# A change to a kernel

A Trainium2 kernel in Tile. Each change is traced through the code before it is run; then its result is given, and at the end why.

## The inputs

The reference program's inputs, by name, type and shape:

~~~text
x: float32 [16, 256, 28, 28]
L0_conv_centroids1: float32 [256, 16, 9]
L0_conv_wsub1: float32 [256, 9, 256]
L0_conv_bn1_gamma: float32 [256]
L0_conv_bn1_beta: float32 [256]
L0_conv_bn1_mean: float32 [256]
L0_conv_bn1_var: float32 [256]
L0_conv_centroids2: float32 [256, 16, 9]
L0_conv_wsub2: float32 [256, 9, 256]
L0_conv_bn2_gamma: float32 [256]
L0_conv_bn2_beta: float32 [256]
L0_conv_bn2_mean: float32 [256]
L0_conv_bn2_var: float32 [256]
L0_conv_se_w1: float32 [256, 16]
L0_conv_se_b1: float32 [16]
L0_conv_se_w2: float32 [16, 256]
L0_conv_se_b2: float32 [256]
~~~

## The kernel

This version passes the check below.

~~~python
from contextlib import ExitStack
import concourse.bass as bass
import concourse.tile as tile
from concourse import mybir
from concourse.masks import make_block_diagonal
from concourse._compat import with_exitstack
F32 = mybir.dt.float32
AF = mybir.ActivationFunctionType
ALU = mybir.AluOpType
AX = mybir.AxisListType
PSUM = bass.MemoryType.PSUM
DRAM = bass.MemoryType.DRAM
P = 128
H = W = 28
HW = H * W
NPAD = (H + 2) * W
K = 16
NCH = 2
NRT = 128
NT = NRT // 4
NQ = NT // 4
NLT = NQ * 9 // 4
ROWS = 9 * NCH
GN_EPS = 1e-5
BN_EPS = 1e-5
S_MIN, S_MAX = 1e-26, 1e32
ONE = ROWS
MROW = ONE + 1
SUM = 9
PXT = ((0, 384), (384, 400))
MAXED = (0, 4)
REACH = 5.0
SHIFT = (0.0, 35.0)
def chan(rt, j):
    return rt + NRT * j
def prow(j, s):
    return 9 * j + 3 * (s % 3) + s // 3
def ctile(i, t):
    return (i + t) % 4
def places():
    first = [chan(rt, j) for m in MAXED for rt in range(16 * m, 16 * m + 16) for j in range(NCH)]
    return first + [c for c in range(NCH * NRT) if c not in first]
@with_exitstack
def kernel_body(
    ctx: ExitStack,
    tc: tile.TileContext,
    x: bass.AP,
    wd1: bass.AP,
    cw1: bass.AP,
    ws1: bass.AP,
    cent2: bass.AP,
    cw2: bass.AP,
    wsub2: bass.AP,
    sorting: bass.AP,
    nhalf: bass.AP,
    mones: bass.AP,
    consts: bass.AP,
    vec: bass.AP,
    se_w1: bass.AP,
    se_b1: bass.AP,
    se_w2: bass.AP,
    out: bass.AP,
):
    nc = tc.nc
    B, C, _ = x.shape
    NB = C // P
    RED = se_w1.shape[1]
    const = ctx.enter_context(tc.tile_pool(name="const", bufs=1))
    dram = ctx.enter_context(tc.tile_pool(name="dram", bufs=1, space=DRAM))
    drot = ctx.enter_context(tc.tile_pool(name="drot", bufs=3, space=DRAM))
    small = ctx.enter_context(tc.tile_pool(name="small", bufs=3))
    p_acc = ctx.enter_context(tc.tile_pool(name="p_acc", bufs=1, space=PSUM))
    p_ring = ctx.enter_context(tc.tile_pool(name="p_ring", bufs=1, space=PSUM))
    gmat = const.tile([P, P], F32, name="gmat")
    make_block_diagonal(nc, gmat, 8)
    ctx.enter_context(tc.manual_schedule())
    ring = [p_ring.tile([P, 2, 512], F32, name=f"pair{i}") for i in range(3)]
    turn = [0]
    def pair():
        turn[0] += 1
        return ring[turn[0] % 3]
    def bank():
        return pair()[:, 0]
    def spare():
        return ring[(turn[0] + 1) % 3][:, 1]
    def view(t, off, dims):
        return bass.AP(t.tensor, t.offset + off, [list(d) for d in dims])
    d_pat = [dram.tile([NRT * ROWS, HW], F32, name=f"pat{i}") for i in range(4)]
    nc.scalar.preload_act_table_set("natural_log_exp_and_others")
    xpool = ctx.enter_context(tc.tile_pool(name="xpool", bufs=2))
    xs = {}
    def load_x(b, xb):
        t = xpool.tile([P, NB, HW], F32, tag="xt", name="xt")
        nc.gpsimd.dma_start(t, xb.rearrange("(b p) n -> p b n", p=P))
        xs[b] = t
    load_x(0, x[0])
    pts = [const.tile([P, 4, 400], F32, name=f"pt{i}") for i in range(6)]
    for t in pts:
        nc.sync.dma_start(t[ONE::32], view(consts, 0, [[0, 4], [0, 4], [1, 400]]))
    def load(ap, name):
        t = const.tile(list(ap.shape), F32, name=name)
        nc.sync.dma_start(t, ap)
        return t
    vecs = load(vec, "vecs")
    nhalf_sb = load(nhalf, "nhalf_sb")
    mones_sb = const.tile([P, 2, 32], F32, name="mones_sb")
    nc.sync.dma_start(mones_sb, mones.rearrange("l p m -> p l m"))
    c2_sb = const.tile([P, NB, K * 9], F32, name="c2_sb")
    nc.sync.dma_start(c2_sb, cent2.rearrange("(b p) m -> p b m", p=P))
    hpool = ctx.enter_context(tc.tile_pool(name="hpool", bufs=1))
    sort_sb = hpool.tile([P, NB * HW], F32, tag="y", name="sort_sb")
    n_in = sorting.shape[1]
    nc.sync.dma_start(sort_sb[:, :n_in], sorting)
    ident, ranks = sort_sb[:, :P], sort_sb[:, P + 2 * C : n_in]
    earlier = sort_sb[:, P : P + 2 * C].rearrange("p (b c) -> p b c", b=NB)
    perm = sort_sb[:, n_in : n_in + NB * C].rearrange("p (b c) -> p b c", b=NB)
    wd = [load(wd1, "wd0"), const.tile([P, NT, 32], F32, name="wd1")]
    cw = [load(cw1, "cw0"), load(cw2, "cw1")]
    ws = [const.tile([P, NLT, C], F32, name=f"ws{l}") for l in range(2)]
    nc.gpsimd.memset(wd[1], 0.0)
    w1_sb = const.tile([P, NB, RED], F32, name="w1_sb")
    nc.sync.dma_start(w1_sb, se_w1.rearrange("(b p) r -> p b r", p=P))
    w2_sb = load(se_w2, "w2_sb")
    b1_sb = const.tile([RED, 1], F32, name="b1_sb")
    nc.sync.dma_start(b1_sb, se_b1.rearrange("(p o) -> p o", o=1))
    ims = [const.tile([P, NB, NPAD], F32, name=f"im{l}") for l in range(2)]
    sides = {dx: const.tile([P, NB, NPAD], F32, name=f"side{dx}") for dx in (0, 2)}
    def rows(t):
        return t.rearrange("p b (r w) -> p b r w", w=W)
    for t in ims + list(sides.values()):
        nc.vector.memset(rows(t)[:, :, 0 :: H + 1], 0.0)
    for dx, col in ((0, 0), (2, W - 1)):
        nc.vector.memset(rows(sides[dx])[:, :, 1 : H + 1, col : col + 1], 0.0)
    nc.vector.tensor_scalar_mul(gmat, gmat, 1.0 / 8.0)
    mhalf = const.tile([P, NB], F32, name="mhalf")
    nc.vector.memset(mhalf, -0.5)
    ones_sq = const.tile([P, P], F32, name="ones_sq")
    nc.vector.memset(ones_sq, 1.0)
    for t in ring:
        nc.vector.memset(t[:, :, 400:416], 1.0)
    mxs = [const.tile([P, 4, 32], F32, name=f"mx{i}") for i in range(2)]
    for t in mxs:
        nc.vector.memset(t, 0.0)
    totals = [const.tile([P, 13 * 8], F32, name=f"total{i}") for i in range(2)]
    for t in totals:
        nc.gpsimd.memset(t, 0.0)
    nb2_sb = const.tile([P, NB], F32, name="nb2_sb")
    nc.vector.tensor_scalar_mul(nb2_sb, vecs[:, :, 8], -1.0)
    def rsqrt(dst, src, eps, n):
        t = small.tile([P, n], F32, name="rs_t")
        nc.gpsimd.tensor_scalar(t, src, eps, None, op0=ALU.add)
        nc.gpsimd.tensor_tensor(dst, t, mhalf[:, :n], ALU.pow)
    bn = []
    def bn_setup():
        for l in range(2):
            ga, be, mu, va = (vecs[:, :, 4 * l + i] for i in range(4))
            sc = const.tile([P, NB], F32, name=f"bnsc{l}")
            sh = const.tile([P, NB], F32, name=f"bnsh{l}")
            rsqrt(sc, va, BN_EPS, NB)
            nc.vector.tensor_mul(sc, sc, ga)
            nc.vector.tensor_mul(sh, mu, sc)
            nc.vector.tensor_sub(sh, be, sh)
            bn.append((sc, sh))
    def scratch(n):
        return kpool.tile([P, 13, 64], F32, tag="k", name="scratch").rearrange("p i m -> p (i m)")[:, :n]
    def sort_channels():
        sc, sh = bn[0]
        key = small.tile([P, NB], F32, name="key")
        pos = scratch(NB * K * 9)
        nc.vector.tensor_scalar_max(pos, c2_sb.rearrange("p b m -> p (b m)"), 0.0)
        sums = small.tile([P, NB * K], F32, name="sums")
        nc.vector.tensor_reduce(sums, pos.rearrange("p (m s) -> p m s", s=9), axis=AX.X, op=ALU.add)
        nc.vector.tensor_reduce(key, sums.rearrange("p (b k) -> p b k", k=K), axis=AX.X, op=ALU.max)
        t = small.tile([P, NB], F32, name="key_t")
        nc.vector.tensor_scalar_mul(t, sc, -1.0)
        nc.vector.tensor_max(t, t, sc)
        nc.vector.scalar_tensor_tensor(t, t, REACH, sh, op0=ALU.mult, op1=ALU.add)
        nc.vector.tensor_mul(key, key, t)
        ps = bank()
        for b in range(NB):
            dg = scratch(P)
            nc.vector.tensor_scalar_mul(dg, ident, key[:, b : b + 1])
            nc.tensor.matmul(ps[:, b * P : (b + 1) * P], lhsT=ones_sq, rhs=dg, start=True, stop=True)
        row = tpool.tile([P, 832], F32, tag="z", name="row")[:, :C]
        nc.vector.tensor_copy(row, ps[:, :C])
        own = small.tile([P, NB], F32, name="key_own")
        rank = small.tile([P, NB], F32, name="rank")
        for b in range(NB):
            dg = scratch(P)
            nc.vector.tensor_mul(dg, row[:, b * P : (b + 1) * P], ident)
            nc.vector.tensor_reduce(own[:, b : b + 1], dg, axis=AX.X, op=ALU.add)
            gt = scratch(C)
            eq = scratch(C)
            nc.vector.tensor_scalar(gt, row, own[:, b : b + 1], None, op0=ALU.is_gt)
            nc.vector.tensor_scalar(eq, row, own[:, b : b + 1], None, op0=ALU.is_equal)
            nc.vector.tensor_mul(eq, eq, earlier[:, b])
            nc.vector.tensor_add(gt, gt, eq)
            nc.vector.tensor_reduce(rank[:, b : b + 1], gt, axis=AX.X, op=ALU.add)
            nc.vector.tensor_scalar(perm[:, b], ranks, rank[:, b : b + 1], None, op0=ALU.is_equal)
    def sort_bn():
        both = small.tile([P, NB, 2], F32, name="bn_both")
        for i in range(2):
            nc.vector.tensor_copy(both[:, :, i], bn[0][i])
        ps = bank()
        for v in range(NB):
            for b in range(NB):
                nc.tensor.matmul(
                    ps[:, 2 * v : 2 * v + 2], lhsT=perm[:, b, v * P : (v + 1) * P], rhs=both[:, b],
                    start=(b == 0), stop=(b == NB - 1),
                )
        for i in range(2):
            nc.vector.tensor_copy(bn[0][i], ps[:, i : 2 * NB : 2])
    PART = 384
    parts = {}
    def load_part(ap, i):
        t = tpool.tile([P, 832], F32, tag="z", name="part")[:, : NB * PART].rearrange("p (b m) -> p b m", b=NB)
        nc.sync.dma_start(t, ap[:, i * PART : (i + 1) * PART].rearrange("(b p) m -> p b m", p=P))
        parts[i] = t
    def sort_ws1(i):
        t = parts.pop(i)
        for j in range(PART // P):
            ps = bank()
            for b in range(NB):
                nc.tensor.matmul(
                    ps[:, :C], lhsT=t[:, b, j * P : (j + 1) * P], rhs=perm[:, b], start=(b == 0), stop=(b == NB - 1)
                )
            w = ws[0][:, i * PART // P + j]
            if j == 1:
                nc.vector.tensor_copy(w, ps[:, :C])
            else:
                nc.scalar.copy(w, ps[:, :C])
    d_c2 = [dram.tile([C, K * 9], F32, name=f"dc2{i}") for i in range(2)]
    d_ws2 = dram.tile([C, 9 * C], F32, name="dws2")
    def by_position(ps, rhs, m):
        for v in range(NB):
            for b in range(NB):
                nc.tensor.matmul(
                    ps[:, v, :m], lhsT=perm[:, b, v * P : (v + 1) * P], rhs=rhs[:, b], start=(b == 0), stop=(b == NB - 1)
                )
    def sort_c2():
        ps = pair()
        by_position(ps, c2_sb, K * 9)
        for i in range(2):
            t = scratch(NB * K * 9).rearrange("p (b m) -> p b m", b=NB)
            if i == 0:
                nc.scalar.copy(t, ps[:, :, : K * 9])
            else:
                nc.scalar.copy(
                    t.rearrange("p b (s k) -> p b s k", k=K), ps[:, :, : K * 9].rearrange("p b (k s) -> p b s k", s=9)
                )
            nc.scalar.dma_start(view(d_c2[i], 0, [[K * 9, P], [P * K * 9, NB], [1, K * 9]]), t)
    def sort_ws2(i):
        t = parts.pop(i)
        ps = pair()
        by_position(ps, t, PART)
        r = tpool.tile([P, 832], F32, tag="z", name="part")[:, : NB * PART].rearrange("p (b m) -> p b m", b=NB)
        nc.scalar.copy(r, ps[:, :, :PART])
        nc.scalar.dma_start(view(d_ws2, i * PART, [[9 * C, P], [P * 9 * C, NB], [1, PART]]), r)
    def place_wd2(j, s):
        m = K * 9
        nc.sync.dma_start(
            wd[1][prow(j, s) :: 32, :, K * j : K * j + K],
            view(d_c2[1], NRT * j * m + s * K, [[m, 4], [4 * m, NT], [1, K]]),
        )
    def place_cw2(c, t, j):
        i, m = (c - t) % 4, K * 9
        p = 32 * c + K * j
        nc.sync.dma_start(
            cw[1][p : p + K, t::4, K * j : K * j + 9],
            view(d_c2[0], (NRT * j + 4 * t + i) * m, [[9, K], [16 * m, NQ], [1, 9]]),
        )
    def place_ws2(i, t, j):
        p = 32 * i + 16 * t + 8 * j
        nc.sync.dma_start(
            ws[1][p : p + 8, : 2 * NQ],
            view(d_ws2, (NRT * j + 4 * t + i) * 9 * C, [[C, 8], [8 * 9 * C, 2 * NQ], [1, C]]),
        )
    def place_tail(i, j):
        nc.sync.dma_start(
            ws[1][32 * i + j : 32 * i + 32 : 2, 2 * NQ :],
            view(d_ws2, (NRT * j + i) * 9 * C + 8 * C, [[4 * 9 * C, 16], [64 * 9 * C, NQ // 4], [1, C]]),
        )
    squares = []
    def square_codes(l):
        wf = wd[l].rearrange("p t m -> p (t m)")
        for c0 in range(0, NT * 32, 384):
            n = min(384, NT * 32 - c0)
            sq = tpool.tile([P, 832], F32, tag="z", name="sq")[:, :n]
            nc.gpsimd.tensor_tensor(sq, wf[:, c0 : c0 + n], wf[:, c0 : c0 + n], ALU.mult)
            squares.append((c0, n, sq))
    def setup_codes(l):
        wf = wd[l].rearrange("p t m -> p (t m)")
        for c0, n, sq in squares:
            ps = bank()
            nc.tensor.matmul(ps[:, :n], lhsT=nhalf_sb, rhs=sq, start=True, stop=True)
            nc.vector.tensor_add(wf[:, c0 : c0 + n], wf[:, c0 : c0 + n], ps[:, :n])
        squares.clear()
        nc.vector.tensor_add(wd[l], wd[l], mones_sb[:, l].unsqueeze(1).to_broadcast([P, NT, 32]))
    tpool = ctx.enter_context(tc.tile_pool(name="tpool", bufs=3))
    epool = ctx.enter_context(tc.tile_pool(name="epool", bufs=2))
    npool = ctx.enter_context(tc.tile_pool(name="npool", bufs=2))
    kpool = ctx.enter_context(tc.tile_pool(name="kpool", bufs=3))
    qpool = ctx.enter_context(tc.tile_pool(name="qpool", bufs=3))
    spool = ctx.enter_context(tc.tile_pool(name="spool", bufs=2))
    gst = {}
    nrm = {}
    def gn_stats(b, k):
        if k == 0:
            gst[b] = small.tile([P, NB, 2], F32, name="gn_mv")
        st = small.tile([P, 2, 6], F32, name="gn_st")
        for i in range(2):
            nc.vector.bn_stats(st[:, i, :], xs[b][:, k, i * (HW // 2) : (i + 1) * (HW // 2)])
        nc.vector.bn_aggr(gst[b][:, k, :], st)
    def gn_mean(b):
        mv = gst[b]
        ps = spare()[:, : 2 * NB]
        nc.tensor.matmul(ps, lhsT=gmat, rhs=mv.rearrange("p b t -> p (b t)"), start=True, stop=True)
        gm = small.tile([P, NB, 2], F32, name="gn_gm", bufs=6)
        nc.scalar.copy(gm.rearrange("p b t -> p (b t)"), ps)
        dv = small.tile([P, NB], F32, name="gn_dv")
        nc.gpsimd.tensor_sub(dv, mv[:, :, 0], gm[:, :, 0])
        nc.gpsimd.tensor_mul(dv, dv, dv)
        gst[b] = gm, dv
    def gn_var(b):
        gm, dv = gst.pop(b)
        ps = spare()[:, :NB]
        nc.tensor.matmul(ps, lhsT=gmat, rhs=dv, start=True, stop=True)
        var = small.tile([P, NB], F32, name="gn_var")
        nc.scalar.copy(var, ps)
        nc.gpsimd.tensor_add(var, var, gm[:, :, 1])
        rstd = small.tile([P, NB], F32, name="gn_rstd", bufs=6)
        rsqrt(rstd, var, GN_EPS, NB)
        nb = small.tile([P, NB], F32, name="gn_nb", bufs=6)
        nc.gpsimd.tensor_mul(nb, gm[:, :, 0], rstd)
        nc.gpsimd.tensor_scalar(nb, nb, -1.0, None, op0=ALU.mult)
        nrm[b] = rstd, nb
    def gn_apply(b, k):
        rstd, nb = nrm[b]
        nc.scalar.activation(
            ims[0][:, k, W : W + HW], xs[b][:, k], AF.Identity, bias=nb[:, k : k + 1], scale=rstd[:, k : k + 1]
        )
        if k == NB - 1:
            xs.pop(b)
    def shift(l, dx, k):
        img, to = rows(ims[l])[:, k, 1 : H + 1], rows(sides[dx])[:, k, 1 : H + 1]
        if dx == 0:
            nc.scalar.copy(to[:, :, 1:W], img[:, :, 0 : W - 1])
        else:
            nc.scalar.copy(to[:, :, 0 : W - 1], img[:, :, 1:W])
    STEPS = [(dx, k, h) for dx in (1, 0, 2) for k in range(NB) for h in range(2)]
    def to_pat(l, i, pat, px=0, n=HW):
        dx, k, h = STEPS[i]
        p0, m = P // 2 * h, P // 2
        v = (ims[l] if dx == 1 else sides[dx])[p0 : p0 + m, k, px:]
        nc.gpsimd.dma_start(
            view(pat, (ROWS * p0 + 9 * k + 3 * dx) * HW + px, [[ROWS * HW, m], [HW, 3], [1, n]]),
            bass.AP(v.tensor, v.offset, [list(v.ap[0]), [W, 3], [1, n]]),
        )
    ys = {}
    se = {}
    def se_hidden(b):
        _, ysum = ys[b]
        ps = spare()[:, :1]
        n = 0
        for k in range(NB):
            for i in range(2):
                nc.tensor.matmul(
                    ps[0:RED], lhsT=w1_sb[:, k, :], rhs=ysum[:, k, i : i + 1],
                    start=(n == 0), stop=(n == 2 * NB - 1),
                )
                n += 1
        hid = small.tile([RED, 1], F32, name="se_hid")
        nc.scalar.activation(hid, ps[0:RED], AF.Relu, bias=b1_sb, scale=1.0 / HW)
        se[b] = hid
    def se_gate(b):
        hid = se.pop(b)
        ps = spare()[:, :NB]
        for k in range(NB):
            nc.tensor.matmul(
                ps[:, k : k + 1], lhsT=w2_sb[:, k * P : (k + 1) * P], rhs=hid, start=True, stop=True
            )
        gt = small.tile([P, NB], F32, name="se_gt")
        for k in range(NB):
            nc.scalar.activation(
                gt[:, k : k + 1], ps[:, k : k + 1], AF.Exp, bias=nb2_sb[:, k : k + 1], scale=-1.0
            )
        se[b] = gt
    def se_scale(b):
        gt = se[b]
        nc.vector.tensor_scalar_add(gt, gt, 1.0)
        nc.vector.reciprocal(gt, gt)
        se[b] = gt
    def half(k, i):
        return slice(None), k, slice(i * (HW // 2), (i + 1) * (HW // 2))
    def gate(b, k, i):
        gt, nb = se[b], nrm[b][1]
        y = ys[b][0][half(k, i)]
        nc.scalar.activation(y, y, AF.Identity, bias=nb[:, k : k + 1], scale=gt[:, k : k + 1])
    def finish(b, k, i):
        y, xt = ys[b][0][half(k, i)], xs[b][half(k, i)]
        rstd, _ = nrm[b]
        nc.vector.scalar_tensor_tensor(y, xt, rstd[:, k : k + 1], y, op0=ALU.mult, op1=ALU.add)
    def relu(b, k, i):
        y = ys[b][0][half(k, i)]
        nc.scalar.activation(y, y, AF.Relu)
    def residual(b, k, i):
        y = ys[b][0][half(k, i)]
        nc.gpsimd.tensor_add(y, y, xs[b][half(k, i)])
    def store(b, ob):
        nc.gpsimd.dma_start(ob.rearrange("(b p) n -> p b n", p=P), ys.pop(b)[0])
        for d in (se, nrm, xs):
            d.pop(b)
    maxed = [0]
    def patches(u, tile):
        px, n = u["px"]
        pt = pts[tile]
        if u["maxed"]:
            u["mx"] = mxs[maxed[0] % 2]
            maxed[0] += 1
        for i in range(4):
            nc.sync.dma_start(
                pt[32 * i : 32 * i + ROWS, :, :n],
                view(u["pat"], (16 * u["m"] + i) * ROWS * HW + px, [[HW, ROWS], [4 * ROWS * HW, 4], [1, n]]),
            )
        u["pt"] = pt
    def logits(u, rows):
        l, n = u["l"], u["px"][1]
        ps = [pair(), pair()]
        for t in range(4):
            for i in range(4):
                c = 32 * ctile(i, t)
                nc.tensor.matmul(
                    ps[t // 2][c : c + 32, t % 2, :n],
                    lhsT=wd[l][32 * i : 32 * i + rows, 4 * u["m"] + t, :],
                    rhs=u["pt"][32 * i : 32 * i + rows, t, :n],
                    start=True, stop=True,
                )
        return ps
    def blocks(u):
        return (u["px"][1] + 31) // 32
    def a_logits(u):
        u["lg"] = logits(u, ONE + 1)
    def a_turn(u):
        nb = blocks(u)
        u["z"] = []
        for ps in u.pop("lg"):
            z = tpool.tile([P, 832], F32, tag="z", name="z")
            nc.vector.transpose(z[:, : 64 * nb].rearrange("p (t m) -> p t m", t=2), ps[:, :, : 32 * nb])
            u["z"].append(z)
    def a_max(u, v):
        nb = blocks(u)
        nc.vector.tensor_reduce(
            u["mx"][:, 2 * v : 2 * v + 2].rearrange("p t (j b) -> p t b j", j=2)[:, :, :nb],
            u["z"].pop(0)[:, : 64 * nb].rearrange("p (t b j k) -> p t b j k", t=2, j=2, k=K),
            axis=AX.X, op=ALU.max,
        )
    def m_turn(u):
        mt = small.tile([P, 4, 32], F32, name="mt")
        nc.vector.transpose(mt.rearrange("p a b -> p (a b)"), u["mx"].rearrange("p a b -> p (a b)"))
        u["mt"] = mt
    def m_out(u):
        d = drot.tile([4 * 256, 32], F32, tag="dm", name="dm")
        for p0, n in ((0, P), (P, 96)):
            nc.sync.dma_start(view(d, 32 * p0, [[32, n], [256 * 32, 4], [1, 32]]), u["mt"][:n])
        u["dm"] = d
    def m_in(u):
        n = u["px"][1]
        for j in range(NCH):
            nc.sync.dma_start(
                u["pt"][MROW + j :: 32, :, :n],
                view(u["dm"], j * 512, [[1024, 4], [256 * 32 + 1024, 4], [1, n]]),
            )
    def b_logits(u):
        u["lg"] = logits(u, MROW + NCH if u["maxed"] else ONE + 1)
    def b_exp(u):
        n = u["px"][1]
        u["e"] = []
        for ps in u.pop("lg"):
            e = epool.tile([P, 2, 400], F32, tag="e", name="e")
            nc.scalar.activation(e[:, :, :n], ps[:, :, :n], AF.Exp, scale=2.0)
            u["e"].append(e)
    def b_num(u):
        l, n = u["l"], u["px"][1]
        es = u.pop("e")
        u["nm"] = [pair(), pair()]
        for t in range(4):
            for i in range(4):
                c = 32 * ctile(i, t)
                nc.tensor.matmul(
                    u["nm"][t // 2][32 * i : 32 * i + 32, t % 2, :n],
                    lhsT=cw[l][c : c + 32, 4 * u["m"] + t, :],
                    rhs=es[t // 2][c : c + 32, t % 2, :n],
                    start=True, stop=True,
                )
    def b_turn(u):
        nb = blocks(u)
        nt = npool.tile([P, 13, 4, 32], F32, tag="nt", name="nt")
        for v, ps in enumerate(u.pop("nm")):
            nc.vector.transpose(
                nt[:, :nb, 2 * v : 2 * v + 2].rearrange("p b t r -> p t b r"),
                ps[:, :, : 32 * nb].rearrange("p t (b r) -> p t b r", r=32),
            )
        rc = small.tile([P, 104], F32, name="rc")
        u["nt"] = nt[:, :nb].rearrange("p b t (j r) -> p (b t j) r", j=2)
        nc.vector.reciprocal(rc[:, : 8 * nb], u["nt"][:, :, SUM])
        u["rc"] = rc[:, : 8 * nb]
    tails = {}
    def c_scale(u):
        nb, m = blocks(u), u["m"]
        key = u["key"], m // 4
        nt, rc = u.pop("nt"), u.pop("rc")
        q = kpool.tile([P, 13, 64], F32, tag="k", name="k")
        nc.gpsimd.tensor_tensor(
            q[:, :nb].rearrange("p b (a s) -> p (b a) s", s=8), nt[:, :, :8],
            rc.unsqueeze(2).to_broadcast([P, 8 * nb, 8]), ALU.mult,
        )
        if m % 4 == 0:
            tails[key] = spool.tile([P, 13, 32], F32, tag="tail", name="tail")
        nc.gpsimd.tensor_tensor(
            tails[key][:, :nb, 8 * (m % 4) : 8 * (m % 4) + 8],
            nt[:, :, 8].rearrange("p (b a) -> p b a", a=8), rc.rearrange("p (b a) -> p b a", a=8), ALU.mult,
        )
        if not u["maxed"]:
            for t, v in zip(totals, (nt[:, :, SUM], rc)):
                nc.gpsimd.tensor_add(t[:, : 8 * nb], t[:, : 8 * nb], v)
        u["k"] = q
    def c_turn(u):
        nb, m = blocks(u), u["m"]
        q = qpool.tile([P, 2, 416], F32, tag="q", name="q")
        nc.vector.transpose(
            q[:, :, : 32 * nb].rearrange("p h (b r) -> p h b r", r=32),
            u.pop("k")[:, :nb].rearrange("p b (h r) -> p h b r", h=2),
        )
        u["q"] = [q[:, 0], q[:, 1]]
        if m % 4 == 3:
            q = spool.tile([P, 416], F32, tag="qt", name="qt")
            nc.vector.transpose(q[:, : 32 * nb], tails.pop((u["key"], m // 4))[:, :nb].rearrange("p b r -> p (b r)"))
            u["q"].append(q)
    accs = {}
    def c_look(u, o, h):
        l, m, n = u["l"], u["m"], u["px"][1]
        key = u["key"], o
        first, last = (m, h) == (0, 0), (m, h) == (NQ - 1, 2)
        if first:
            accs[key] = p_acc.tile([P, 512], F32, tag=f"acc{o}", name=f"acc{o}")
        nc.tensor.matmul(
            accs[key][:, :n], lhsT=ws[l][:, 2 * m + h if h < 2 else 2 * NQ + m // 4, o * P : (o + 1) * P],
            rhs=u["q"][h][:, :n], start=first, stop=last,
        )
        if last:
            evacuate(u, o, accs.pop(key))
    def evacuate(u, o, acc):
        l, b, pi = u["l"], u["b"], u["pi"]
        px, n = u["px"]
        sc, sh = bn[l]
        if l == 0:
            nc.scalar.activation(
                ims[1][:, o, W + px : W + px + n], acc[:, :n], AF.Relu,
                bias=sh[:, o : o + 1], scale=sc[:, o : o + 1],
            )
        else:
            if b not in ys:
                y = hpool.tile([P, NB, HW], F32, tag="y", name="y")
                ysum = small.tile([P, NB, 2], F32, name="ysum")
                ys[b] = y, ysum
            y, ysum = ys[b]
            nc.scalar.activation(
                y[:, o, px : px + n], acc[:, :n], AF.Identity,
                bias=sh[:, o : o + 1], scale=sc[:, o : o + 1], accum_out=ysum[:, o, pi : pi + 1],
            )
    LC = 3
    LOOKS = [(m, o, h) for m in range(NQ) for o in range(2) for h in range(3 if m % 4 == 3 else 2)]
    LOGITS, LOAD, MOVE, EXP, LOOK_A, NUM, TURN, SMALL, LOOK_B, MAX, LOOK_C, TURN_BACK, REST = range(13)
    class Plan:
        def __init__(self, step, lead, lb):
            self.step = step
            self.lead = lead
            self.lb = lb
            self.ns = len(PXT) * NQ * step
            self.end = self.ns + LC * step
            self.jobs = {}
            self.tiles = []
            self.loads = []
        def at(self, slot, pos, f, *a):
            self.jobs.setdefault((slot, pos), []).append((f, a))
        def emit(self):
            free = [-99] * len(pts)
            for slot, last, u in sorted(self.loads, key=lambda v: v[:2]):
                tile = free.index(min(free))
                assert free[tile] <= slot
                free[tile] = last
                self.at(slot, LOAD, patches, u, tile)
            for n0, of in self.tiles:
                slots = [n0 + (LC + q) * self.step for q in range(NQ)]
                more = [2 if (s, MAX) in self.jobs else 0 for s in slots]
                k, room = 0, len(LOOKS) - sum(more)
                for q, s in enumerate(slots):
                    n = (q + 1) * room // NQ - q * room // NQ + more[q]
                    for i, (m, o, h) in enumerate(LOOKS[k : k + n]):
                        self.at(s, LOOK_A if i < n // 2 + n % 2 - more[q] // 2 else LOOK_B if i < n - more[q] else LOOK_C, c_look, of[m], o, h)
                    k += n
            for key in sorted(self.jobs):
                for f, a in self.jobs[key]:
                    f(*a)
        def stage(self, l, b, pat, s0, maxed):
            at = self.at
            for pi, px in enumerate(PXT):
                n0 = s0 + pi * NQ * self.step
                of = []
                for m in range(NQ):
                    s = n0 + m * self.step
                    u = {"l": l, "b": b, "pi": pi, "px": px, "pat": pat, "key": (l, b, pi), "m": m, "maxed": m in maxed}
                    of.append(u)
                    if m in maxed:
                        a = s - self.lb
                        self.loads.append((a - self.lead, s, u))
                        at(a, MAX, a_logits, u)
                        at(a, MAX, a_turn, u)
                        at(a + 1, TURN_BACK, a_max, u, 0)
                        at(a + 2, TURN_BACK, a_max, u, 1)
                        at(a + 2, TURN_BACK, m_turn, u)
                        at(a + 3, MOVE, m_out, u)
                        at(a + 4, MOVE, m_in, u)
                    else:
                        self.loads.append((s - self.lead, s, u))
                    at(s, LOGITS, b_logits, u)
                    at(s, EXP, b_exp, u)
                    at(s, NUM, b_num, u)
                    at(s, TURN, b_turn, u)
                    at(s, TURN, c_scale, u)
                    at(s + 1, TURN_BACK, c_turn, u)
                self.tiles.append((n0, of))
        def prep(self, l, pat, t):
            for i, dx in enumerate((0, 2)):
                for k in range(NB):
                    self.at(t + 4 * i + 2 + k, REST, shift, l, dx, k)
            for i in range(len(STEPS)):
                self.at(t + i, REST, to_pat, l, i, pat)
        def prep_near(self, l, pat, t, slots, t2, slots2):
            for i, dx in enumerate((0, 2)):
                for k in range(NB):
                    self.at(t + i, REST, shift, l, dx, k)
            for i in range(len(STEPS)):
                self.at(t + i * slots // len(STEPS), REST, to_pat, l, i, pat, *PXT[0])
                self.at(t2 + i * slots2 // len(STEPS), REST, to_pat, l, i, pat, *PXT[1])
        def norm(self, b, t):
            self.at(t, REST, gn_stats, b, 0)
            self.at(t + 1, REST, gn_stats, b, 1)
            self.at(t + 2, SMALL, gn_mean, b)
            self.at(t + 3, SMALL, gn_var, b)
            self.at(t + 4, REST, gn_apply, b, 0)
            self.at(t + 5, REST, gn_apply, b, 1)
        def close(self, b, ob, te, pace):
            self.at(te, SMALL, se_hidden, b)
            self.at(te + 1, SMALL, se_gate, b)
            self.at(te + 1, REST, se_scale, b)
            for n, (k, i) in enumerate((k, i) for k in range(NB) for i in range(2)):
                self.at(te + 2 + n // 2, REST, gate, b, k, i)
                self.at(te + 3 + n // pace, REST, finish, b, k, i)
                self.at(te + 4 + n // pace, REST, relu, b, k, i)
                self.at(te + 5 + n // pace, REST, residual, b, k, i)
            self.at(te + 5 + 3 // pace, REST, store, b, ob)
    NS = len(PXT) * NQ
    stages = [(0, 0)]
    for b in range(B):
        if b + 1 < B:
            stages.append((0, b + 1))
        stages.append((1, b))
    def pat_of(l, b):
        return d_pat[2 * l + b % 2]
    for k in range(NB):
        gn_stats(0, k)
    gn_mean(0)
    gn_var(0)
    for k in range(NB):
        gn_apply(0, k)
    for i, (dx, k, h) in enumerate(STEPS):
        if dx != 1 and h == 0:
            shift(0, dx, k)
        to_pat(0, i, d_pat[0], *PXT[0])
    square_codes(0)
    setup_codes(0)
    bn_setup()
    sort_channels()
    sort_bn()
    plan = Plan(1, 3, 6)
    for si, (l, b) in enumerate(stages):
        t = si * NS
        plan.stage(l, b, pat_of(l, b), t, () if l == 0 else MAXED)
        if l == 0 and b >= 1:
            n0 = -3 if b == 1 else t - 2 * NS - 3
            plan.at(n0 - 2, REST, load_x, b, x[b])
            plan.norm(b, n0)
            plan.prep(0, pat_of(0, b), {1: 1, 2: 32, 3: 56}.get(b, t - 2 * NS + 3))
        if l == 1:
            if b in (0, B - 1):
                t0 = t - NS + LC
                plan.prep_near(1, pat_of(1, b), t0, 4, t0 + 4, 8)
            else:
                plan.prep(1, pat_of(1, b), 44 if b == 1 else t - 2 * NS + LC + 1)
            plan.at(t + NS, REST, load_x, b, x[b])
            plan.close(b, out[b], t + NS + LC, 1 if b < B - 2 else 2)
    for i in range(len(STEPS)):
        plan.at(i // 3, REST, to_pat, 0, i, d_pat[0], *PXT[1])
    n1 = NLT * P // PART
    for i in range(n1):
        if i < 2:
            plan.at(-6, REST, load_part, ws1, i)
            plan.at(-1, REST, sort_ws1, i)
        else:
            plan.at((i - 2) * 3 // 4 - 1, REST, load_part, ws1, i)
            plan.at((i - 2) * 3 // 4, (LOOK_A, LOOK_B)[i % 2], sort_ws1, i)
    plan.at(3, REST, sort_c2)
    for i in range(9 * C // PART):
        plan.at(3 + i, REST, load_part, wsub2, i)
        plan.at(4 + i, REST, sort_ws2, i)
    moves = [(place_wd2, j, s) for j in range(NCH) for s in range(9)]
    moves += [(place_cw2, i, t, j) for j in range(NCH) for i in range(4) for t in range(4)]
    moves += [(place_ws2, i, t, j) for j in range(NCH) for i in range(4) for t in range(2)]
    moves += [(place_tail, i, j) for j in range(NCH) for i in range(4)]
    for i, (f, *a) in enumerate(moves):
        plan.at(6 + i // 3, REST, f, *a)
    plan.at(14, REST, square_codes, 1)
    plan.at(15, REST, setup_codes, 1)
    plan.emit()
    good = small.tile([P, 2], F32, name="good")
    for i, lim in enumerate((S_MAX, 1.0 / S_MIN)):
        t = small.tile([P, 1], F32, name="ext")
        nc.vector.tensor_reduce(t, totals[i], axis=AX.X, op=ALU.max)
        nc.vector.tensor_scalar(good[:, i : i + 1], t, lim, None, op0=ALU.is_le)
    ps = bank()
    nc.tensor.matmul(ps[0:1, 0:2], lhsT=ones_sq[:, 0:1], rhs=good, start=True, stop=True)
    count = small.tile([1, 1], F32, name="count")
    nc.vector.tensor_reduce(count, ps[0:1, 0:2], axis=AX.X, op=ALU.add)
    bad = small.tile([1, 1], mybir.dt.int32, name="bad")
    nc.vector.tensor_scalar(bad, count, -1.0, 2.0 * P, op0=ALU.mult, op1=ALU.add)
    flag = nc.values_load(bad[0:1, 0:1])
    with tc.If(flag > 0):
        with tc.For_i(0, B) as bi:
            load_x("g", x[bass.ds(bi, 1)].rearrange("o c n -> (o c) n"))
            plan = Plan(8, 3, 6)
            plan.norm("g", 0)
            plan.prep(0, d_pat[0], 8)
            s0 = 32
            plan.stage(0, "g", d_pat[0], s0, range(NQ))
            plan.prep(1, d_pat[2], s0 + plan.end)
            s1 = s0 + plan.end + 24
            plan.stage(1, "g", d_pat[2], s1, range(NQ))
            plan.at(s1 + plan.end - 4, REST, load_x, "g", x[bass.ds(bi, 1)].rearrange("o c n -> (o c) n"))
            plan.close("g", out[bass.ds(bi, 1)].rearrange("o c n -> (o c) n"), s1 + plan.end, 1)
            plan.emit()
_NAMES = ("L0_conv_centroids1", "L0_conv_centroids2"), ("L0_conv_wsub1", "L0_conv_wsub2")
def _lay_out(inputs):
    import numpy as np
    f = lambda n: np.asarray(inputs[n], dtype=np.float32)
    x = f("x")
    bsz, ch = x.shape[:2]
    arrays = {"in_x": x.reshape(bsz, ch, -1)}
    for l in range(2):
        cent, wsub = f(_NAMES[0][l]), f(_NAMES[1][l])
        wd = np.zeros((P, NT, 32), np.float32)
        cw = np.zeros((P, NT, 32), np.float32)
        ws = np.zeros((P, NLT, ch), np.float32)
        for rt in range(NRT):
            t, i = divmod(rt, 4)
            m, t4 = divmod(t, 4)
            for j in range(NCH):
                c, p = chan(rt, j), 32 * ctile(i, t) + K * j
                cw[p : p + K, t, K * j + SUM] = 1.0
                if l == 1:
                    continue
                for s in range(9):
                    wd[32 * i + prow(j, s), t, K * j : K * j + K] = cent[c, :, s]
                    cw[p : p + K, t, K * j + s] = cent[c, :, s]
                    if s < 8:
                        ws[32 * i + 16 * (t4 % 2) + 8 * j + s, 2 * m + t4 // 2] = wsub[c, s]
                    else:
                        ws[32 * i + 8 * (m % 4) + 2 * t4 + j, 2 * NQ + m // 4] = wsub[c, s]
        if l == 1:
            arrays["in_cent2"], arrays["in_cw2"], arrays["in_wsub2"] = cent.reshape(ch, -1), cw, wsub.reshape(ch, -1)
            continue
        arrays["in_wd1"], arrays["in_cw1"], arrays["in_ws1"] = wd, cw, ws.transpose(2, 1, 0).reshape(ch, -1)
    c = np.arange(ch)
    ranks = np.zeros(ch, np.float32)
    ranks[places()] = c
    earlier = (c[None, :] < c[:, None]).astype(np.float32)
    arrays["in_sorting"] = np.concatenate([np.eye(P, dtype=np.float32), earlier[:P], earlier[P:], np.tile(ranks, (P, 1))], 1)
    nhalf = np.zeros((P, P), np.float32)
    mones = np.zeros((2, P, 32), np.float32)
    for i in range(4):
        nhalf[32 * i : 32 * i + 32, 32 * i + ONE] = -0.5
        for j in range(NCH):
            mones[:, 32 * i + MROW + j, K * j : K * j + K] = -1.0
        for l in range(2):
            mones[l, 32 * i + ONE] = -SHIFT[l] / 2
    arrays["in_nhalf"], arrays["in_mones"] = nhalf, mones
    arrays["in_consts"] = np.ones((1, HW), np.float32)
    names = [f"L0_conv_bn{l}_{v}" for l in "12" for v in ("gamma", "beta", "mean", "var")] + ["L0_conv_se_b2"]
    arrays["in_vec"] = np.stack([f(n).reshape(-1, P).T for n in names], axis=2)
    for n in ("se_w1", "se_b1", "se_w2"):
        arrays["in_" + n] = f("L0_conv_" + n)
    return {n: np.ascontiguousarray(a) for n, a in arrays.items()}, x.shape
def kernel(**inputs):
    import concourse.bacc as _bacc
    import concourse.tile as _tile
    from concourse import mybir as _mybir
    from concourse.bass_utils import run_bass_kernel_spmd as _run
    nc = _bacc.Bacc("TRN2", target_bir_lowering=False, num_devices=1)
    arrays, shape = _lay_out(inputs)
    args = [nc.dram_tensor(n, a.shape, _mybir.dt.from_np(a.dtype), kind="ExternalInput").ap() for n, a in arrays.items()]
    flat = arrays["in_x"].shape
    args.append(nc.dram_tensor("out_0_dram", flat, _mybir.dt.float32, kind="ExternalOutput").ap())
    with _tile.TileContext(nc) as tc:
        kernel_body(tc, *args)
    r = _run(nc, [arrays], core_ids=[0])
    return r.results[0]["out_0_dram"].reshape(shape)
~~~

## The check

Each version is built for the chip and then run in the instruction-level simulator with its race detector on. The run must end, and the outputs must be finite and agree with the reference within bounds. A version can fail by a data race, a semaphore race, a deadlock, NaN or inf, wrong values, a read of memory that it has not written, or a refusal by the build. The simulator fills memory that was never written with NaN and refuses most reads of bytes that still belong to an earlier tile. Tile gives a tile its slot at its first write; tiles of one tag take their slots in the order in which the code first writes them, while other ready work may be reordered; a deadlock over slots is found when the kernel is built.

## Change 1, to the kernel above

~~~diff
--- before.py
+++ after.py
@@ -297,7 +297,7 @@
         squares.clear()
         nc.vector.tensor_add(wd[l], wd[l], mones_sb[:, l].unsqueeze(1).to_broadcast([P, NT, 32]))
     tpool = ctx.enter_context(tc.tile_pool(name="tpool", bufs=3))
-    epool = ctx.enter_context(tc.tile_pool(name="epool", bufs=2))
+    epool = ctx.enter_context(tc.tile_pool(name="epool", bufs=4))
     npool = ctx.enter_context(tc.tile_pool(name="npool", bufs=2))
     kpool = ctx.enter_context(tc.tile_pool(name="kpool", bufs=3))
     qpool = ctx.enter_context(tc.tile_pool(name="qpool", bufs=3))
@@ -568,7 +568,7 @@
                 y[:, o, px : px + n], acc[:, :n], AF.Identity,
                 bias=sh[:, o : o + 1], scale=sc[:, o : o + 1], accum_out=ysum[:, o, pi : pi + 1],
             )
-    LC = 3
+    LC = 4
     LOOKS = [(m, o, h) for m in range(NQ) for o in range(2) for h in range(3 if m % 4 == 3 else 2)]
     LOGITS, LOAD, MOVE, EXP, LOOK_A, NUM, TURN, SMALL, LOOK_B, MAX, LOOK_C, TURN_BACK, REST = range(13)
     class Plan:
@@ -625,10 +625,10 @@
                         self.loads.append((s - self.lead, s, u))
                     at(s, LOGITS, b_logits, u)
                     at(s, EXP, b_exp, u)
-                    at(s, NUM, b_num, u)
-                    at(s, TURN, b_turn, u)
-                    at(s, TURN, c_scale, u)
-                    at(s + 1, TURN_BACK, c_turn, u)
+                    at(s + 1, NUM, b_num, u)
+                    at(s + 1, TURN, b_turn, u)
+                    at(s + 1, TURN, c_scale, u)
+                    at(s + 2, TURN_BACK, c_turn, u)
                 self.tiles.append((n0, of))
         def prep(self, l, pat, t):
             for i, dx in enumerate((0, 2)):
~~~

### Trace

1. The hunks in order:
- `epool` goes from `bufs=2` to `bufs=4`; tag `e`, `[P, 2, 400]` fp32.
- `LC` goes from 3 to 4. It moves the look slots `n0 + (LC + q) * self.step`, `self.end`, `prep_near`'s `t0`, the general `prep(1, ...)` and `close`.
- `b_num`, `b_turn` and `c_scale` move from slot s to s+1, and `c_turn` from s+1 to s+2. They touch the PSUM ring, tags `nt`, `k`, `q`, `tail` and `qt`, and `u["e"]`.

2. Space. One `e` buffer is 2·400·4 = 3200 bytes, so growth is 6400.
- Large const tiles: `pts` 38400, `ws` 36864, `wd` and `cw` 16384, `ims` and `sides` 26880, `c2_sb` 1152, the rest about 5120, giving about 124800.
- Pools: `xpool` 12544, `hpool` 6272, `tpool` 9984, `epool` 12800, `npool` 13312, `kpool` 9984, `qpool` 9984, `spool` 6656, giving 81536.
- `small`: about 5400, mostly `mt` 1536 and `rc` 1248.

The total is about 211700, against about 208 KiB, the usable trn2 size that the Trainium skill's SBUF page gives. It appears to fit by about 1.1 KB. Padding is not printed, so a small doubt remains.

3. Are four `e` buffers enough? Slot s runs EXP(s) (position 3), then NUM(s-1) (position 5). At EXP(s), two tiles of s-1 and two of s are live, which is four. NUM(s-1) frees two before EXP(s+1). This closes.

4. PSUM ring. LOGITS(s) takes two pairs, and EXP reads them in the same slot. NUM(s-1) then takes the third pair and reuses the first; TURN drains both before MAX or `spare()` at SMALL. Every pair has its reader emitted before it is rewritten, so this closes.

5. Do looks precede `c_turn`? `c_turn(m)` is at n0+m+2 and look slot q is at n0+4+q, so m ≤ q+1 is needed. `LOOKS` ends per m at 4, 8, 12, 18, 22, 26, 30, 36.
- No MAX slots: cumulative 4, 9, 13, 18, 22, 27, 31, 36. q=1 reaches m=2, which is legal.
- MAX slots stay put, so q=3/7 becomes q=2/6. With both: 4, 8, 14, 18, 22, 26, 32, 36. q=2 reaches m=3 and q=6 reaches m=7, both legal.
- `qpool`: c_turn(0) of the next tile falls at q=6, behind that slot's looks, with only m=7 live, so three buffers suffice.

The next tile's first look, at n0+12, follows the last one at n0+11, so the single `acc` buffers also hold.

6. `close` at t+20 follows the last look at t+8+4+7 = t+19. For B-2 the store is at t+26, and the next `y` is first written at t+27. This closes.

7. Is pattern data complete before its load? For `(1, 0)`, t = 32. `prep_near` gets `t0 = t - NS + LC` = 20. Stage `(0, 0)` finishes `ims[1]` at 8+4+7 = 19, so its input is ready. Steps go to `t + i * slots // len(STEPS)` = 20 + i·4//12: i=0–2 at 20, 3–5 at 21, 6–8 at 22, 9–11 at 23, all at REST.

The first maxed unit has s = 32 and `a = s - self.lb` = 26. `self.loads.append((a - self.lead, s, u))` puts its load at slot 23, position LOAD = 1. REST is 12, and `for key in sorted(self.jobs)` emits LOAD first.

8. Does that load need steps 9–11? m=0 reads rt 0–15, all 18 rows each. Step i=10 is (dx=2, k=1, h=0): p0 = 0, partitions 0–63, rows 9+6 to 9+8 of each. Those rows lie inside the load. Step 10 is emitted at slot 23 REST, after the load. With `LC = 3` the steps ran at 19–22, so the load at 23 followed them all.

9. What are the bytes then? `pat_of(1, 0)` is `d_pat[2]`, a DRAM tile with `bufs=1`, and no earlier stage writes it. Tile orders the later write behind the read, so no race arises; the load takes bytes never written, which the simulator fills with NaN. They are bound for `pt`, where the `rows` = ONE+1 of `a_logits` span them. The same `pt` serves `b_logits`.

10. The last image repeats it: steps at t-12 to t-9, load at t-9. There the bytes are stale. Middle images have wide margin (t-16 against t-9).

11. The slot rotation itself holds. The certain fault is `prep_near` moved one slot later while the MAX load stays fixed. It is met at slot 23 on every schedule: an unwritten DRAM read whose visible form is NaN. The forecast is NaN on the way to the output, with a reported read of unwritten memory the nearest alternative and a space refusal less likely.

Verdict before the run: it produces NaN or inf (chance of passing: 4 in 100).

### Result

The version deadlocked.

~~~text
DeadlockException: Deadlock detected!
Tile q_33763 (needed by I-33764, InstStreamTranspose from kernel.py::530) is waiting for a slot of tag 'q' (without tag= or offset=, a tile's tag is its name) of pool 'qpool' (bufs=3); all of that tag's slots are held by q_33526, q_33605, q_33684.
If the tiles on a line above must be live at the same time, raise bufs= for their tag or give some of them another tag.
  line 813, in kernel: with _tile.TileContext(nc) as tc:
~~~

## Trying a fix

The message names the fourth `q` tile in a row, in `c_turn`, with all three `qpool` buffers held. The cause is that `LC = 4` is multiplied by `self.step`, while `c_turn` moved one slot. Under `Plan(8, 3, 6)` the first looks move from n0+24 to n0+32. `c_turn` runs at n0+2, n0+10, n0+18 and n0+26, so the fourth tile waits for looks emitted after it. Step 5 counted only step 1. The repair must delay looks by one slot at either step; a fourth `q` buffer would need 3328 bytes, more than the roughly 1.1 KB of step 2. The same slip from `LC` moved `prep_near` past the loads at slots 23 and 31, as steps 7 and 8 show for the first; its start is mended too.

~~~diff
--- before.py
+++ after.py
@@ -592,5 +592,5 @@
                 self.at(slot, LOAD, patches, u, tile)
             for n0, of in self.tiles:
-                slots = [n0 + (LC + q) * self.step for q in range(NQ)]
+                slots = [n0 + (LC - 1 + q) * self.step + 1 for q in range(NQ)]
                 more = [2 if (s, MAX) in self.jobs else 0 for s in slots]
                 k, room = 0, len(LOOKS) - sum(more)
@@ -695,5 +695,5 @@
         if l == 1:
             if b in (0, B - 1):
-                t0 = t - NS + LC
+                t0 = t - NS + LC - 1
                 plan.prep_near(1, pat_of(1, b), t0, 4, t0 + 4, 8)
             else:
~~~

At step 8, looks run at n0+25+8q and `c_turn` at n0+8m+2. The cumulative looks 4, 9, 13, 18, 22, 27, 31, 36 finish tile m-3 before each turn, so three `q` buffers suffice. At step 1 looks stay at n0+4+q. `prep_near` starts at slot 19 REST, after the last evacuation there, and ends at 22 and 30, before loads at 23 and 31. The tight SBUF total is the main remaining risk; passing is likely. Chance of passing: 85 in 100.

The patched version passed the check.

The pass shows that the build now orders the slots and the outputs agree; the patched version was not run on a chip. It is not printed whether the run took the `tc.If(flag > 0)` branch, so for the fallback the pass shows for certain only that it builds. The looks hunk cures the deadlock; the `prep_near` hunk was not tested alone. In the fallback, looks lag by one slot rather than a full step, and `self.end` stays at 160 though the last look is at slot 145 of the stage. "must delay looks by one slot at either step" is too strong: at step 8, n0+24 also precedes n0+26. Of `prep_near`'s second part only i=11 came after the load at 31, harmlessly: m=0 does not read its rows.

## Why change 1 failed

The rule comes from `bufs=3`, Tile's slot order and `tc.manual_schedule()`, under which every engine issues its instructions in the order written: a `q` tile keeps its slot until its `c_look` matmuls have read it. Before the change, the fallback's first look slot, n0+24, finished m=0 ahead of the fourth turn at n0+25.

A second rule covers the pattern data: a load must be emitted after the writes whose data it needs. `LC = 3` ended `prep_near`'s first part at slot 22, ahead of the load at 23.

On a chip. The build stops while the instructions are being ordered, so no program exists and nothing reaches a chip.

The trace in hindsight. Step 5 went wrong. It wrote "look slot q is at n0+4+q" and closed `qpool` with "three buffers suffice", which holds only for `step` 1. Its check that turns precede looks was needed and is right for `step` 1; it lacked the count for the other step. No step visited `Plan(8, 3, 6)`.

Steps 7 to 9 describe a second ordering fault that the code bears out, not run here because the build stopped first. Of the writes at slot 23 REST only i=10 matters to the load at 23: i=9 and i=11 have h = 1 and write rt 64–127, while m=0 reads rt 0–15.

Step 10 of the trace is wrong that all middle images have a wide margin: if image 1 is a middle image, its `prep` runs from slot 44 to 55 and its first load is at 55, which is harmless because i=11 alone comes late. Step 11 wrote "The slot rotation itself holds", which is false for `Plan(8, 3, 6)`, and so forecast NaN; the build's slot deadlock precedes any run.

To carry over. When a lag constant such as `LC` is multiplied by a step but the stage offsets beside it are not, count the live tiles of each rotating tag for every step the kernel builds a plan with, including a conditional fallback.
